# A change to a kernel

A Trainium2 kernel in raw Bass. Each change is traced through the code before it is run; then its result is given, and at the end why.

## The inputs

From the reference program:

~~~python
kernel_name = 'mk_adj_preln_d2_adj_128_8f1b4a'
~~~

The reference program's inputs, by name, type and shape:

~~~text
x: float32 [16, 1024, 128]
adj: float32 [1024, 1024]
L0_gnn_weight: float32 [128, 128]
L0_gnn_bias: float32 [128]
L1_gnn_w3_w: float32 [128, 256]
L1_gnn_w3_b: float32 [128]
L1_gnn_u3_w: float32 [128, 128]
L1_gnn_u3_b: float32 [128]
L1_gnn_w4_w: float32 [128, 256]
L1_gnn_w4_b: float32 [128]
L1_gnn_w5_w: float32 [128, 256]
L1_gnn_w5_b: float32 [128]
L1_gnn_u5_w: float32 [128, 128]
L1_gnn_u5_b: float32 [128]
~~~

## The kernel

This version passes the check below. Parts that the changes do not touch are left out, as marked.

~~~python
import concourse.bass as bass
from concourse import mybir
from contextlib import ExitStack
def gnn_kernel(nc, x, adj, w0, b0, w3, b3, u3, c3, w4, b4, w5, b5, u5, c5, out):
    F32 = mybir.dt.float32
    F32R = mybir.dt.float32r
    F16 = mybir.dt.float16
    I32 = mybir.dt.int32
    ACT = mybir.ActivationFunctionType
    ALU = mybir.AluOpType
    BATCHES, NODES, D = x.shape
    P = 128
    BLOCKS = NODES // P
    HALF = NODES // 2
    HB = BLOCKS // 2
    PAIRS = BATCHES // 2
    STEPS = 5
    HRS = 2 + 2 * STEPS
    LAST = HRS - 1
    QS = 2 * STEPS
# ... lines 21 to 30 stand in the diff
    x_dram = x.rearrange("n (p b) d -> n p (b d)", b=BLOCKS)
# ... lines 32 to 34 left out
    with ctx:
        def sb(name, shape, dt=F32):
            return ctx.enter_context(nc.sbuf_tensor(name, shape, dt))
# ... lines 38 to 41 left out
        def sem(name):
            return ctx.enter_context(nc.semaphore(name))
        adj_hi = sb("adj_hi", [P, BLOCKS, NODES], F16)
        adj_lo = sb("adj_lo", [P, BLOCKS, NODES], F16)
# ... lines 46 to 67 stand in the diff
        x_in = two("x_in", [P, BLOCKS, D])
        x1 = two("x1", [P, BLOCKS, D])
        y = two("y", [P, BLOCKS, D])
# ... lines 71 to 75 left out
        h16_hi = two("h16_hi", [P, NODES], F16)
        h16_lo = two("h16_lo", [P, NODES], F16)
# ... lines 78 to 81 left out
        rstd = two("rstd", [P, BLOCKS])
# ... lines 83 to 91 stand in the diff
        rh_lo = sb("rh_lo", [P, NODES], F16)
        cand = sb("cand", [P, NODES])
        w_in = cand[:, 0:6 * D].rearrange("p (k d) -> p k d", d=D)
        ps_m = [bank("ps_m0"), bank("ps_m1")]
        ps_v = [bank("ps_v0"), bank("ps_v1")]
# ... lines 97 to 113 stand in the diff
        bias_done = sem("bias_done")
        adjT_done = sem("adjT_done")
        adj_hi_done = sem("adj_hi_done")
        adj_lo_done = sem("adj_lo_done")
# ... lines 118 to 125 stand in the diff
        hu_done = sem("hu_done")
# ... lines 127 to 131 left out
        m_hi_done = sem("m_hi_done")
        h16_hi_done = sem("h16_hi_done")
        nh_hi_done = sem("nh_hi_done")
        hu_copied = sem("hu_copied")
        r_ready = sem("r_ready")
        z_ready = sem("z_ready")
# ... lines 138 to 144 stand in the diff
        m_lo_done = sem("m_lo_done")
        h16_lo_done = sem("h16_lo_done")
        nh_lo_done = sem("nh_lo_done")
        r_sum = sem("r_sum")
# ... lines 149 to 163 left out
        def cols(half):
            return slice(half * HALF, (half + 1) * HALF)
        def blks(half):
            return slice(half * HB, (half + 1) * HB)
        def flat(t, half):
            return t[:, blks(half), :].rearrange("p b d -> p (b d)")
# ... lines 170 to 186 left out
        def before_all(p):
            return type(p) is int and p == 0
# ... lines 189 to 192 left out
        def n_steps(p, j, i):
            return QS * p + (max(j - 2, 0) + 2 * i)
# ... lines 195 to 200 left out
        def moments(e, p, layer, slot):
            n, op = n_stats(p, layer, slot), moment_op[layer]
            c = MOMENT_OPS * n
            st, v, t, r, g = stats[slot], var_eps[slot], newton[slot], rstd[slot], gap[slot]
            def wait_apart(done):
                e.wait_ge(op, c + done)
                if e is nc.gpsimd:
                    e.sem_inc(moment_asked, 1)
            e.wait_ge(stats_done[layer], n + 1)
            e.tensor_tensor(mean[slot][:, :], st[:, :, 1], st[:, :, 4], op=ALU.add)
            e.tensor_tensor(g[:, :], st[:, :, 1], st[:, :, 4], op=ALU.subtract)
            e.tensor_tensor(v[:, :], st[:, :, 2], st[:, :, 5], op=ALU.add).then_inc(op, 1)
            e.wait_ge(op, c + 1)
            e.tensor_tensor(g[:, :], g[:, :], g[:, :], op=ALU.mult)
            e.tensor_scalar(mean[slot][:, :], mean[slot][:, :], -0.5, None, ALU.mult)
            e.tensor_scalar(v[:, :], v[:, :], 1.0 / D, EPS, ALU.mult, ALU.add).then_inc(op, 1)
            wait_apart(2)
            e.tensor_scalar(g[:, :], g[:, :], 0.25, None, ALU.mult).then_inc(op, 1)
            e.wait_ge(op, c + 3)
            e.tensor_tensor(v[:, :], v[:, :], g[:, :], op=ALU.add).then_inc(op, 1)
            wait_apart(4)
            e.tensor_scalar(r[:, :].bitcast(I32), v[:, :].bitcast(I32), -0.5, RSQRT_GUESS, ALU.mult, ALU.add)
            e.tensor_scalar(g[:, :], v[:, :], 0.5, None, ALU.mult).then_inc(op, 1)
            for k in range(NEWTON_STEPS):
                last_by = SCALE16 if k == NEWTON_STEPS - 1 else 1.0
                e.wait_ge(op, c + 4 * k + 5)
                e.tensor_tensor(t[:, :], r[:, :], r[:, :], op=ALU.mult).then_inc(op, 1)
                e.wait_ge(op, c + 4 * k + 6)
                if e is nc.vector:
                    e.scalar_tensor_tensor(out=t[:, :], in0=t[:, :], scalar=-last_by, in1=g[:, :],
                                           op0=ALU.mult, op1=ALU.mult).then_inc(op, 1)
                    e.wait_ge(op, c + 4 * k + 7)
                    e.scalar_tensor_tensor(out=r[:, :], in0=t[:, :], scalar=1.5 * last_by, in1=r[:, :],
                                           op0=ALU.add, op1=ALU.mult).then_inc(op, 2)
                    continue
                e.tensor_tensor(t[:, :], t[:, :], g[:, :], op=ALU.mult).then_inc(op, 1)
                wait_apart(4 * k + 7)
                e.tensor_scalar(t[:, :], t[:, :], -last_by, 1.5 * last_by, ALU.mult, ALU.add).then_inc(op, 1)
                e.wait_ge(op, c + 4 * k + 8)
                e.tensor_tensor(r[:, :], r[:, :], t[:, :], op=ALU.mult).then_inc(op, 1)
            e.wait_ge(op, c + MOMENT_OPS - 1)
            e.tensor_tensor(shift[slot][:, :], mean[slot][:, :], r[:, :], op=ALU.mult).then_inc(op, 1)
        block = ctx.enter_context(nc.Block())
        @block.sync
        def _(sp):
# ... lines 246 to 249 left out
            def store(p, slot):
                sp.wait_ge(out_ready, 2 * (2 * p + slot + 1))
                sp.dma_start(out_dram[bass.ds(2 * p + slot, 1), :, :].rearrange("n p f -> p (n f)"),
                             y[slot][:, :, :].rearrange("p b d -> p (b d)")).then_inc(stored[slot], 16)
            load_x(0, 0)
# ... lines 255 to 267 stand in the diff
                if turns(p, j):
# ... lines 269 to 276 stand in the diff
                                                   ).then_inc(turned[half], 16)
                if j == 2 and not after_all(p):
                    for slot in range(2):
                        sp.wait_ge(x1_ready, 2 * (2 * p + slot + 1))
# ... lines 281 to 287 left out
            for slot in range(2):
                sp.wait_ge(stored[slot], 16 * (PAIRS + 1))
        @block.gpsimd
        def _(pool):
            pool.memset(ones[:, :], 1.0)
            pool.memset(ident[:, :], 0.0).then_inc(ident_done, 1)
            pool.wait_ge(ident_done, 1)
# ... lines 295 to 302 stand in the diff
                    last = nc.gpsimd.tensor_scalar(y[slot][:, b, :], x_in[slot][:, b, :], rstd[slot][:, b:b + 1],
                                                   shift[slot][:, b:b + 1], ALU.mult, ALU.add)
                last.then_inc(y_layer0_ready, 1)
            def rest_first_h(p, slot):
                pool.wait_ge(h_hi_first_done, 2 * p + slot + 1)
                for half in range(2):
                    c = cols(half)
# ... lines 310 to 320 stand in the diff
                    rest_first_h(p, slot)
# ... lines 322 to 325 left out
        @block.tensor
# ... lines 327 to 333 stand in the diff
                        pe.wait_ge(adj_hi_done, 2 * (b - 3) + half + 1)
                        pe.wait_ge(adj_lo_done, 2 * (b - 3) + half + 1)
                    for k in range(HB):
                        last = nc.tensor.transpose(ps_adj[2 * (b % 3) + half][:, k * P:(k + 1) * P],
# ... lines 338 to 349 stand in the diff
            def big(p, j, i, half, blocks):
                slot = j % 2
                for k in blocks:
                    part = k // HB
                    if half == 0 and k % HB == 0 and j < 4:
# ... lines 355 to 381 stand in the diff
                    last = nc.tensor.transpose(ps_v[half][:, k * P:(k + 1) * P], h[slot][:, c:c + P], ident[:, :])
                last.then_inc(done, 1)
            def transpose_y(p, slot):
                pe.wait_ge(y0_ready, n_stats(p, 1, slot) + 1)
                pe.wait_ge(y1_ready, n_stats(p, 1, slot) + 1)
                for half in range(2):
                    for k in range(HB):
                        last = nc.tensor.transpose(ps_v[half][:, k * P:(k + 1) * P],
                                                   y[slot][:, half * HB + k, :], ident[:, :])
                    last.then_inc(yT_done, 1)
# ... lines 392 to 396 left out
            def half_round(p, j, i):
# ... lines 398 to 421 left out
                big(p, j, i, 0, range(cut, BLOCKS))
# ... lines 423 to 429 stand in the diff
                if j < 2:
                    if j == 1:
                        pe.wait_ge(l0_ready, 2 * n_l0(p, 1))
                    elif first:
                        pe.wait_ge(w_hi_done, 1)
                        pe.wait_ge(w_lo_done, 1)
                    else:
                        pe.wait_ge(z_sum, q)
                    for half in range(2):
                        pe.wait_ge(m_hi_done, 2 * g + half + 1)
# ... lines 440 to 474 left out
                else:
                    pe.wait_ge(cand_ready, 2 * q)
# ... lines 477 to 479 left out
            for half in range(2):
                pe.wait_ge(h_ready, 2 * QS * PAIRS - 1 + half)
# ... lines 482 to 510 stand in the diff
                act.wait_ge(y_layer0_ready, n_stats(p, 0, slot) + 1)
                round_y(slot, 0)
                round_y(slot, 1)
            def normalise1(p, slot):
# ... lines 515 to 520 left out
                last.then_inc(y0_ready, 1)
# ... lines 522 to 527 left out
            def round_first_h(p, j):
                act.wait_ge(y_copied, 2 * n_l0(p, j))
# ... lines 530 to 553 stand in the diff
            def half_round(p, j, i):
                slot, g, q = j % 2, n_all(p, j, i), n_steps(p, j, i)
                first, final = before_all(p) and j == 0, after_all(p)
                other = 1 - slot
                if j > 2 or (j == 0 and not first):
                    candidate(q - 1)
                if turns(p, j):
                    for half in range(2):
                        act.wait_ge(h_ready, 2 * (q - 1) + half + 1)
                        nc.scalar.activation(h16_hi[other][:, cols(half)], h[other][:, cols(half)], ACT.Copy
# ... lines 564 to 570 stand in the diff
                if j == 0 and not first:
# ... lines 572 to 581 left out
                if j in (1, 2):
                    for half in range(2):
                        act.wait_ge(yT_done, 2 * n_l0(p, other) + half + 1)
                        nc.scalar.activation(h[other][:, cols(half)], ps_v[half][:, :], ACT.Relu
                                             ).then_inc(y_copied, 1)
                if j < 2:
# ... lines 588 to 594 stand in the diff
                            act.wait_ge(z_sum, q)
# ... lines 596 to 609 left out
                for half in range(2):
                    c = cols(half)
                    act.wait_ge(rh_done, 2 * q + half + 1)
                    nc.scalar.activation(rh_hi[:, c], rh[:, c], ACT.Copy).then_inc(rh_hi_done, 1)
# ... lines 614 to 618 left out
            pair_schedule(act, half_round)
# ... lines 620 to 664 stand in the diff
                nc.vector.tensor_add(bias[:, BR:BR + 1], bias_in[:, 2:3], bias_in[:, 1:2])
                nc.vector.tensor_add(bias[:, BV:BV + 1], bias_in[:, 3:4], bias_in[:, 4:5])
# ... lines 667 to 680 stand in the diff
                if blocks[-1] == BLOCKS - 1:
                    last.then_inc(stats_done[layer], 1)
            def layernorm1(p, slot):
# ... lines 684 to 687 left out
                for b in range(HB, BLOCKS):
                    last = nc.vector.tensor_scalar(y[slot][:, b, :], x1[slot][:, b, :], rstd[slot][:, b:b + 1],
                                                   shift[slot][:, b:b + 1], ALU.mult, ALU.add)
                last.then_inc(y1_ready, 1)
            def split_y(n, slot):
                for half in range(2):
                    dve.wait_ge(nh_hi_done, 2 * n + half + 1)
# ... lines 695 to 707 stand in the diff
                    dve.wait_ge(cand_ready, 2 * q + half + 1)
                    nc.vector.scalar_tensor_tensor(out=cand[:, c], in0=cand[:, c], scalar=SCALE16, in1=h[slot][:, c],
                                                   op0=ALU.mult, op1=ALU.subtract).then_inc(diff_done, 1)
# ... lines 711 to 720 left out
            def rest_h16(slot, q):
                for half in range(2):
                    c = cols(half)
# ... lines 724 to 756 stand in the diff
                first, final = before_all(p) and j == 0, after_all(p)
                if j in (1, 2):
                    for half in range(2):
                        n = 2 * (n_l0(p, j) - 1) + half + 1
                        dve.wait_ge(h_done, n)
                        nc.vector.tensor_add(flat(x1[other], half), flat(x_in[other], half), ps_v[half][:, :]
                                             ).then_inc(x1_ready, 1)
# ... lines 764 to 783 stand in the diff
                    rest_turned_weights()
# ... lines 785 to 803 stand in the diff
                for half in range(2):
# ... lines 805 to 811 stand in the diff
                    split_y(4 * p + 4, other)
                for half in range(2):
                    c = cols(half)
                    dve.wait_ge(r_ready, 2 * q + half + 1)
                    nc.vector.tensor_mul(rh[:, c], rh[:, c], h[slot][:, c]).then_inc(rh_done, 1)
                for half in range(2):
                    c = cols(half)
                    dve.wait_ge(rh_hi_done, 2 * q + half + 1)
                    nc.vector.tensor_sub(rh_lo[:, c], rh[:, c], rh_hi[:, c]).then_inc(rh_lo_done, 1)
# ... lines 821 to 830 stand in the diff
# ... lines 831 to 856 left out
~~~

## The check

Each version is built for the chip and then run in the instruction-level simulator with its race detector on. The run must end, and the outputs must be finite and agree with the reference within bounds. A version can fail by a data race, a semaphore race, a deadlock, NaN or inf, wrong values, a read of memory that it has not written, or a refusal by the build. The simulator fills memory that was never written with NaN and refuses most reads of bytes that still belong to an earlier tile.

## Change 1, to the kernel above

~~~diff
--- before.py
+++ after.py
@@ -21,10 +21,11 @@
     AHEAD = 2
     EPS = 1e-5
     SCALE16 = 4096.0
-    SCALE16_EXP = 12
-    TOP_EXP = 13
+    TOP_EXP = 15
+    M_SCALE = 2.0 ** -26
+    M_EXP = TOP_EXP + 12 - 26 - TOP_EXP
     EXP_UNIT = float(1 << 23)
-    ADJ_LEAST, U_LEAST = 37.0, 107.0
+    LEAST_EXP = 37.0
     NEWTON_STEPS = 3
     MOMENT_OPS = 6 + 4 * NEWTON_STEPS
     RSQRT_GUESS = float(0x5F3759DF)
@@ -46,22 +47,24 @@
         adj_in = sb("adj_in", [P, BLOCKS, NODES])
         ident = sb("ident", [P, P])
         ones = sb("ones", [P, P])
-        row_max = sb("row_max", [P, BLOCKS])
-        row_exp = sb("row_exp", [P, BLOCKS], I32)
-        row_scale = sb("row_scale", [P, BLOCKS])
-        row_inv = sb("row_inv", [P, BLOCKS])
-        diag = sb("diag", [P, BLOCKS, P])
-        spread = sb("spread", [P, NODES])
+        block_max = sb("block_max", [P, BLOCKS])
+        tops = sb("tops", [P, 2])
+        top_diag = sb("top_diag", [P, 2, P])
+        top = sb("top", [P, 2])
+        top_exp = sb("top_exp", [P, 2], I32)
+        top_scale = sb("top_scale", [P, 2])
+        top_inv = sb("top_inv", [P, 2])
+        m_inv = sb("m_inv", [P, 1])
+        l0_inv = sb("l0_inv", [P, 1])
         L0, WZ, WR, WV, UZR, UV = range(6)
         w_raw = sb("w_raw", [P, 6, D])
-        w_hi = sb("w_hi", [P, 4, D], F32R)
-        w_lo = sb("w_lo", [P, 4, D], F32R)
-        u_hi = sb("u_hi", [P, 2, D], F16)
-        u_lo = sb("u_lo", [P, 2, D], F16)
-        u_max = sb("u_max", [P, 2])
-        u_exp = sb("u_exp", [P, 2], I32)
-        u_scale = sb("u_scale", [P, 2])
-        u_inv = sb("u_inv", [P, 2])
+        w_hi = sb("w_hi", [P, 6, D], F16)
+        w_lo = sb("w_lo", [P, 6, D], F16)
+        w_max = sb("w_max", [P, 5])
+        u5_max = sb("u5_max", [P, 1])
+        w_exp = sb("w_exp", [P, 4], I32)
+        w_scale = sb("w_scale", [P, 4])
+        w_inv = sb("w_inv", [P, 4])
         BZ, BR, BV, B0 = range(4)
         bias_in = sb("bias_in", [P, 6])
         bias = sb("bias", [P, 4])
@@ -83,9 +86,8 @@
         var_eps = two("var_eps", [P, BLOCKS])
         newton = two("newton", [P, BLOCKS])
         shift = two("shift", [P, BLOCKS])
-        m = sb("m", [P, NODES])
-        m_hi = sb("m_hi", [P, NODES], F32R)
-        m_lo = sb("m_lo", [P, NODES], F32R)
+        m_hi = sb("m_hi", [P, NODES], F16)
+        m_lo = sb("m_lo", [P, NODES], F16)
         hu = sb("hu", [P, NODES])
         rh = sb("rh", [P, NODES])
         rh_hi = sb("rh_hi", [P, NODES], F16)
@@ -97,17 +99,18 @@
         ps_u = [bank("ps_u0"), bank("ps_u1")]
         ps_r = [bank("ps_r0"), bank("ps_r1")]
         ps_adj = ps_r + ps_v + ps_u
+        w0_in = sem("w0_in")
         weights_in = sem("weights_in")
         biases_in = sem("biases_in")
         adj_in_done = [sem(f"adj_in_done{k}") for k in range(BLOCKS)]
         ident_done = sem("ident_done")
-        row_op = sem("row_op")
-        u_op = sem("u_op")
-        adj_scaled = sem("adj_scaled")
-        diag_done = sem("diag_done")
-        spread_done = sem("spread_done")
-        spread_ready = sem("spread_ready")
+        top_op = sem("top_op")
+        top_spread = sem("top_spread")
+        top_ready = sem("top_ready")
+        w_op = sem("w_op")
         w_sum = sem("w_sum")
+        w_maxed = sem("w_maxed")
+        w_scaled = sem("w_scaled")
         wT_done = sem("wT_done")
         w_hi_done = sem("w_hi_done")
         w_lo_done = sem("w_lo_done")
@@ -118,8 +121,8 @@
         x_loaded = [sem(f"x_loaded{s}") for s in range(2)]
         stored = [sem(f"stored{s}") for s in range(2)]
         turn_asked = sem("turn_asked")
-        turned_hi = [sem(f"turned_hi{k}") for k in range(2)]
-        turned_lo = [sem(f"turned_lo{k}") for k in range(2)]
+        turned_hi = [[sem(f"turned_hi{s}{k}") for k in range(2)] for s in range(2)]
+        turned_lo = [[sem(f"turned_lo{s}{k}") for k in range(2)] for s in range(2)]
         big_done = sem("big_done")
         h_done = sem("h_done")
         end_done = sem("end_done")
@@ -138,7 +141,6 @@
         rh_hi_done = sem("rh_hi_done")
         cand_ready = sem("cand_ready")
         h_hi_first_done = sem("h_hi_first_done")
-        m_ready = sem("m_ready")
         l0_ready = sem("l0_ready")
         y0_ready = sem("y0_ready")
         y_copied = sem("y_copied")
@@ -255,13 +257,6 @@
             for b in range(BLOCKS):
                 sp.dma_start(adj_in[:, b, :], adj_dram[b, :, :]).then_inc(adj_in_done[b], 16)
             load_x(0, 1)
-            for n, w in enumerate((w3, w4, w5)):
-                sp.dma_start(w_in[:, 2 * n:2 * n + 2, :], w.rearrange("o (a c) -> o a c", a=2)
-                             ).then_inc(weights_in, 16)
-            for k, w in ((UZR, u3), (UV, u5), (L0, w0)):
-                sp.dma_start(w_raw[:, k, :], w).then_inc(weights_in, 16)
-            for n, v in enumerate((b3, c3, b4, b5, c5, b0)):
-                sp.dma_start(bias_in[:, n:n + 1], v.rearrange("(d a) -> d a", a=1)).then_inc(biases_in, 16)
             for slot in range(2):
                 sp.sem_inc(stored[slot], 16)
             def half_round(p, j, i):
@@ -269,8 +264,8 @@
                     n, other = n_steps(p, j, i) - 1, 1 - j % 2
                     to_hi, to_lo = (nh_hi[other], nh_lo[other]) if 3 <= j < LAST else (n16_hi, n16_lo)
                     for half in range(2):
-                        for done, source, dest, turned in ((h16_hi_done, h16_hi[other], to_hi, turned_hi),
-                                                           (h16_lo_done, h16_lo[other], to_lo, turned_lo)):
+                        for done, source, dest, turned in ((h16_hi_done, h16_hi[other], to_hi, turned_hi[other]),
+                                                           (h16_lo_done, h16_lo[other], to_lo, turned_lo[other])):
                             sp.wait_ge(done, 2 * n + half + 1)
                             sp.sem_inc(turn_asked, 1)
                             sp.dma_start_transpose(dest[:, blks(half), :], source[:, cols(half)]
@@ -295,8 +290,7 @@
             pool.affine_select(out=ident[:, :], in_=ident[:, :], compare_op=ALU.not_equal, fill=1.0, base=0,
                                pattern=[[-1, P]], channel_multiplier=1).then_inc(ident_done, 1)
             def layernorm0(p, slot):
-                if not (before_all(p) and slot == 0):
-                    moments(nc.gpsimd, p, 0, slot)
+                moments(nc.gpsimd, p, 0, slot)
                 pool.wait_ge(moment_op[0], MOMENT_OPS * (n_stats(p, 0, slot) + 1))
                 pool.sem_inc(moment_asked, 1)
                 for b in range(BLOCKS):
@@ -310,11 +304,34 @@
                     last = nc.gpsimd.tensor_tensor(h16_lo[slot][:, c], h[slot][:, c], h16_hi[slot][:, c],
                                                    op=ALU.subtract)
                 last.then_inc(h_lo_first_done, 1)
+            def scale_weights():
+                Z, R, V, U = range(4)
+                pool.wait_ge(top_ready, 1)
+                pool.wait_ge(w_maxed, 1)
+                nc.gpsimd.tensor_scalar(u5_max[:, :], w_max[:, 4:5], 1.0 / SCALE16, None, ALU.mult)
+                nc.gpsimd.tensor_scalar(w_max[:, V:V + 1], w_max[:, V:V + 1], m_inv[:, :], 1.0, ALU.mult, ALU.mult
+                                        ).then_inc(w_op, 1)
+                pool.wait_ge(w_op, 1)
+                nc.gpsimd.tensor_scalar(w_max[:, V:V + 1], w_max[:, V:V + 1], u5_max[:, :], None, ALU.max
+                                        ).then_inc(w_op, 1)
+                pool.wait_ge(w_op, 2)
+                nc.gpsimd.tensor_scalar(w_exp[:, :], w_max[:, 0:4].bitcast(I32), 1.0 / EXP_UNIT, LEAST_EXP,
+                                        ALU.mult, ALU.max).then_inc(w_op, 1)
+                pool.wait_ge(w_op, 3)
+                nc.gpsimd.tensor_scalar(w_scale[:, :].bitcast(I32), w_exp[:, :], -EXP_UNIT,
+                                        (254 + TOP_EXP) * EXP_UNIT, ALU.mult, ALU.add)
+                nc.gpsimd.tensor_scalar(w_inv[:, :].bitcast(I32), w_exp[:, :], EXP_UNIT, -TOP_EXP * EXP_UNIT,
+                                        ALU.mult, ALU.add).then_inc(w_op, 1)
+                pool.wait_ge(w_op, 4)
+                nc.gpsimd.tensor_scalar(w_inv[:, Z:R + 1], w_inv[:, Z:R + 1], m_inv[:, :], 1.0, ALU.mult, ALU.mult)
+                nc.gpsimd.tensor_scalar(w_inv[:, U:U + 1], w_inv[:, U:U + 1], 1.0 / SCALE16, 1.0, ALU.mult, ALU.mult)
+                for w, by, also in ((WZ, Z, 1.0), (WR, R, 1.0), (WV, V, m_inv[:, :]), (UZR, U, 1.0),
+                                    (UV, V, 1.0 / SCALE16)):
+                    last = nc.gpsimd.tensor_scalar(w_raw[:, w, :], w_raw[:, w, :], w_scale[:, by:by + 1], also,
+                                                   ALU.mult, ALU.mult)
+                last.then_inc(w_scaled, 1)
             layernorm0(0, 0)
-            pool.wait_ge(row_op, 4 * BLOCKS)
-            nc.gpsimd.tensor_tensor(diag[:, :, :], ident[:, None, :].broadcast_to([P, BLOCKS, P]),
-                                    row_inv[:, :, None].broadcast_to([P, BLOCKS, P]), op=ALU.mult
-                                    ).then_inc(diag_done, 1)
+            scale_weights()
             layernorm0(0, 1)
             with pool.Fori(0, PAIRS - 1) as p:
                 for slot in range(2):
@@ -327,7 +344,7 @@
         def _(pe):
             pe.wait_ge(ident_done, 2)
             def transpose_adj(b):
-                pe.wait_ge(adj_scaled, b + 1)
+                pe.wait_ge(adj_in_done[b], 16)
                 source = adj_in[:, b, :].rearrange("p (q k) -> p k q", k=BLOCKS)
                 for half in range(2):
                     if b >= 3:
@@ -338,12 +355,17 @@
                                                    source[:, half * HB + k, :], ident[:, :])
                     last.then_inc(adjT_done, 1)
             def transpose_weights():
-                pe.wait_ge(w_sum, 1)
+                pe.wait_ge(w_scaled, 1)
                 for k in range(1, 6):
                     last = nc.tensor.transpose(ps_r[k // 5][:, (k - 1) % 4 * D:((k - 1) % 4 + 1) * D],
                                                w_raw[:, k, :], ident[:, :])
                 last.then_inc(wT_done, 1)
-            for b in range(BLOCKS - 2):
+            for b in range(3):
+                transpose_adj(b)
+            pe.wait_ge(top_op, 4)
+            nc.tensor.matmul(ps_m[0][:, 0:2 * P], ones[:, :], top_diag[:, :, :].rearrange("p k n -> p (k n)"),
+                             start=True, stop=True).then_inc(top_spread, 1)
+            for b in range(3, BLOCKS - 2):
                 transpose_adj(b)
             pe.wait_ge(adj_hi_done, BLOCKS)
             pe.wait_ge(adj_lo_done, BLOCKS)
@@ -355,27 +377,18 @@
                         pe.wait_ge(nh_hi_done, 2 * (4 * p + j) + part + 1)
                         pe.wait_ge(nh_lo_done, 2 * (4 * p + j) + part + 1)
                     elif half == 0 and k % HB == 0:
-                        pe.wait_ge(turned_hi[part], 16 * (n_steps(p, j, i) - 1))
-                        pe.wait_ge(turned_lo[part], 16 * (n_steps(p, j, i) - 1))
+                        pe.wait_ge(turned_hi[slot][part], 16 * (STEPS * p + ((j - 4) // 2 + i + 1)))
+                        pe.wait_ge(turned_lo[slot][part], 16 * (STEPS * p + ((j - 4) // 2 + i + 1)))
                     for n, (a, b) in enumerate(((nh_hi, adj_hi), (nh_hi, adj_lo), (nh_lo, adj_hi))):
                         last = nc.tensor.matmul(ps_m[half][:, :], a[slot][:, k, :], b[:, k, cols(half)],
                                                 start=(k == 0 and n == 0), stop=(k == BLOCKS - 1 and n == 2))
                 if blocks[-1] == BLOCKS - 1:
                     last.then_inc(big_done, 1)
-            def spread_rows():
-                pe.wait_ge(diag_done, 1)
-                for half in range(2):
-                    last = nc.tensor.matmul(ps_v[half][:, :], ones[:, :], flat(diag, half), start=True, stop=True)
-                last.then_inc(spread_done, 1)
-            def pair_product(bank_out, hi, lo, w, a_hi, a_lo, half, start, stop):
+            def product(bank_out, w, a_hi, a_lo, half, start=True, stop=True):
                 c = cols(half)
-                nc.tensor.matmul(bank_out[:, :], hi[:, w, :], a_hi[:, c], start=start, stop=False)
-                nc.tensor.matmul(bank_out[:, :], hi[:, w, :], a_lo[:, c], start=False, stop=False)
-                return nc.tensor.matmul(bank_out[:, :], lo[:, w, :], a_hi[:, c], start=False, stop=stop)
-            def product(bank_out, w, a_hi, a_lo, half, start=True, stop=True):
-                if w >= UZR:
-                    return pair_product(bank_out, u_hi, u_lo, w - UZR, a_hi, a_lo, half, start, stop)
-                return pair_product(bank_out, w_hi, w_lo, w, a_hi, a_lo, half, start, stop)
+                nc.tensor.matmul(bank_out[:, :], w_hi[:, w, :], a_hi[:, c], start=start, stop=False)
+                nc.tensor.matmul(bank_out[:, :], w_hi[:, w, :], a_lo[:, c], start=False, stop=False)
+                return nc.tensor.matmul(bank_out[:, :], w_lo[:, w, :], a_hi[:, c], start=False, stop=stop)
             def transpose_h(slot, half, done):
                 for k in range(HB):
                     c = (half * HB + k) * P
@@ -423,7 +436,6 @@
                 if first:
                     pe.wait_ge(adj_hi_done, 2 * BLOCKS)
                     pe.wait_ge(adj_lo_done, 2 * BLOCKS)
-                    spread_rows()
                 big(p, j, i, 1, range(BLOCKS))
                 if first:
                     transpose_weights()
@@ -482,29 +494,30 @@
                 transpose_h(1, half, end_done)
         @block.scalar
         def _(act):
+            act.dma_start(w_raw[:, L0, :], w0).then_inc(w0_in, 16)
             nc.scalar.preload_act_table(ACT.Sigmoid)
-            def scale_adj(b):
-                act.wait_ge(row_op, 4 * b + 3)
-                nc.scalar.activation(adj_in[:, b, :], adj_in[:, b, :], ACT.Identity,
-                                     scale=row_scale[:, b:b + 1]).then_inc(adj_scaled, 1)
+            act.wait_ge(adj_in_done[HB - 1], 16)
+            for n, w in enumerate((w3, w4, w5)):
+                act.dma_start(w_in[:, 2 * n:2 * n + 2, :], w.rearrange("o (a c) -> o a c", a=2)
+                              ).then_inc(weights_in, 16)
+            for k, w in ((UZR, u3), (UV, u5)):
+                act.dma_start(w_raw[:, k, :], w).then_inc(weights_in, 16)
+            for n, v in enumerate((b3, c3, b4, b5, c5, b0)):
+                act.dma_start(bias_in[:, n:n + 1], v.rearrange("(d a) -> d a", a=1)).then_inc(biases_in, 16)
             def round_adj(b):
                 for half in range(2):
                     act.wait_ge(adjT_done, 2 * b + half + 1)
                     nc.scalar.activation(adj_hi[:, blks(half), b * P:(b + 1) * P],
                                          ps_adj[2 * (b % 3) + half][:, :].rearrange("p (k q) -> p k q", q=P),
-                                         ACT.Copy).then_inc(adj_hi_done, 1)
+                                         ACT.Identity, scale=top_scale[:, 0:1]).then_inc(adj_hi_done, 1)
             def round_weights():
-                act.wait_ge(weights_in, 6 * 16)
-                nc.scalar.activation(w_hi[:, L0, :], w_raw[:, L0, :], ACT.Copy).then_inc(w_hi_done, 1)
+                act.wait_ge(w0_in, 16)
+                nc.scalar.activation(w_hi[:, L0, :], w_raw[:, L0, :], ACT.Identity, scale=top_scale[:, 1:2]
+                                     ).then_inc(w_hi_done, 1)
             def round_turned_weights():
                 act.wait_ge(wT_done, 1)
-                nc.scalar.activation(w_hi[:, 1:4, :].rearrange("p k d -> p (k d)"), ps_r[0][:, 0:3 * D], ACT.Copy)
-                nc.scalar.activation(u_hi[:, 0, :], ps_r[0][:, 3 * D:4 * D], ACT.Copy)
-                nc.scalar.activation(u_hi[:, 1, :], ps_r[1][:, 0:D], ACT.Copy).then_inc(w_hi_done, 1)
-            def copy_spread():
-                act.wait_ge(spread_done, 1)
-                for half in range(2):
-                    nc.scalar.activation(spread[:, cols(half)], ps_v[half][:, :], ACT.Copy).then_inc(spread_ready, 1)
+                nc.scalar.activation(w_hi[:, 1:5, :].rearrange("p k d -> p (k d)"), ps_r[0][:, :], ACT.Copy)
+                nc.scalar.activation(w_hi[:, 5, :], ps_r[1][:, 0:D], ACT.Copy).then_inc(w_hi_done, 1)
             def round_y(slot, half):
                 nc.scalar.activation(flat(nh_hi[slot], half), flat(y[slot], half), ACT.Relu).then_inc(nh_hi_done, 1)
             def round_y0(p, slot):
@@ -530,24 +543,21 @@
                 nc.scalar.activation(h16_hi[j - 1][:, :], h[j - 1][:, :], ACT.Copy
                                      ).then_inc(h_hi_first_done, 1)
             def round_m(g, half):
-                act.wait_ge(m_ready, 2 * g + half + 1)
-                nc.scalar.activation(m_hi[:, cols(half)], m[:, cols(half)], ACT.Copy).then_inc(m_hi_done, 1)
+                act.wait_ge(big_done, 2 * g + half + 1)
+                nc.scalar.activation(m_hi[:, cols(half)], ps_m[half][:, :], ACT.Copy, scale=M_SCALE
+                                     ).then_inc(m_hi_done, 1)
             def copy_hu(q):
                 for half in range(2):
                     act.wait_ge(hu_done, 2 * q + half + 1)
                     nc.scalar.activation(hu[:, cols(half)], ps_u[half][:, :], ACT.Identity,
-                                         scale=u_inv[:, 0:1]).then_inc(hu_copied, 1)
+                                         scale=w_inv[:, 3:4]).then_inc(hu_copied, 1)
             def candidate(q):
                 for half in range(2):
                     act.wait_ge(v_done, 2 * q + half + 1)
                     nc.scalar.activation(cand[:, cols(half)], ps_v[half][:, :], ACT.Tanh,
-                                         bias=bias[:, BV:BV + 1], scale=u_inv[:, 1:2]).then_inc(cand_ready, 1)
-            scale_adj(0)
-            scale_adj(1)
-            round_adj(0)
-            for b in range(1, BLOCKS):
-                if b + 1 < BLOCKS:
-                    scale_adj(b + 1)
+                                         bias=bias[:, BV:BV + 1], scale=w_inv[:, 2:3]).then_inc(cand_ready, 1)
+            act.wait_ge(top_ready, 1)
+            for b in range(BLOCKS):
                 round_adj(b)
                 if b == HB - 1:
                     round_y0(0, 0)
@@ -564,7 +574,6 @@
                                              ).then_inc(h16_hi_done, 1)
                 if first:
                     round_weights()
-                    copy_spread()
                 round_m(g, 0)
                 if j in (1, 2):
                     normalise1(p, other)
@@ -588,7 +597,7 @@
                     for half in range(2):
                         act.wait_ge(l0_done, 2 * n_l0(p, j) + half + 1)
                         nc.scalar.activation(h[slot][:, cols(half)], ps_u[half][:, :], ACT.Identity,
-                                             bias=bias[:, B0:B0 + 1]).then_inc(l0_ready, 1)
+                                             bias=bias[:, B0:B0 + 1], scale=l0_inv[:, :]).then_inc(l0_ready, 1)
                     if j == 1:
                         round_first_h(p, j)
                         if not before_all(p):
@@ -620,45 +629,54 @@
             candidate(QS * PAIRS - 1)
         @block.vector
         def _(dve):
-            def row_power(b):
-                c = 4 * b
-                part = slice(b, b + 1)
+            def block_top(b):
                 dve.wait_ge(adj_in_done[b], 16)
-                nc.vector.tensor_reduce(row_max[:, part], adj_in[:, b, :], axis=mybir.AxisListType.X, op=ALU.max,
-                                        apply_absolute_value=True).then_inc(row_op, 1)
-                dve.wait_ge(row_op, c + 1)
-                nc.vector.tensor_scalar(row_exp[:, part], row_max[:, part].bitcast(I32), 1.0 / EXP_UNIT, ADJ_LEAST,
-                                        ALU.mult, ALU.max).then_inc(row_op, 1)
-                dve.wait_ge(row_op, c + 2)
-                nc.vector.tensor_scalar(row_scale[:, part].bitcast(I32), row_exp[:, part], -EXP_UNIT,
-                                        (254 + TOP_EXP) * EXP_UNIT, ALU.mult, ALU.add).then_inc(row_op, 1)
-                nc.vector.tensor_scalar(row_inv[:, part].bitcast(I32), row_exp[:, part], EXP_UNIT,
-                                        -(TOP_EXP + SCALE16_EXP) * EXP_UNIT, ALU.mult, ALU.add).then_inc(row_op, 1)
+                last = nc.vector.tensor_reduce(block_max[:, b:b + 1], adj_in[:, b, :], axis=mybir.AxisListType.X,
+                                               op=ALU.max, apply_absolute_value=True)
+                if b == BLOCKS - 1:
+                    last.then_inc(top_op, 1)
+            def top_factors():
+                dve.wait_ge(w0_in, 16)
+                nc.vector.tensor_reduce(tops[:, 1:2], w_raw[:, L0, :], axis=mybir.AxisListType.X, op=ALU.max,
+                                        apply_absolute_value=True)
+                dve.wait_ge(top_op, 1)
+                nc.vector.tensor_reduce(tops[:, 0:1], block_max[:, :], axis=mybir.AxisListType.X, op=ALU.max
+                                        ).then_inc(top_op, 1)
+                dve.wait_ge(top_op, 2)
+                dve.wait_ge(ident_done, 2)
+                for k in range(2):
+                    nc.vector.tensor_scalar(top_diag[:, k, :], ident[:, :], tops[:, k:k + 1], None, ALU.mult
+                                            ).then_inc(top_op, 1)
+                dve.wait_ge(top_spread, 1)
+                nc.vector.tensor_reduce(top[:, :], ps_m[0][:, 0:2 * P].rearrange("p (k n) -> p k n", k=2),
+                                        axis=mybir.AxisListType.X, op=ALU.max).then_inc(top_op, 1)
+                dve.wait_ge(top_op, 5)
+                nc.vector.tensor_scalar(top_exp[:, :], top[:, :].bitcast(I32), 1.0 / EXP_UNIT, LEAST_EXP,
+                                        ALU.mult, ALU.max).then_inc(top_op, 1)
+                dve.wait_ge(top_op, 6)
+                nc.vector.tensor_scalar(top_inv[:, :].bitcast(I32), top_exp[:, :], EXP_UNIT, -TOP_EXP * EXP_UNIT,
+                                        ALU.mult, ALU.add).then_inc(top_op, 1)
+                nc.vector.tensor_scalar(top_scale[:, :].bitcast(I32), top_exp[:, :], -EXP_UNIT,
+                                        (254 + TOP_EXP) * EXP_UNIT, ALU.mult, ALU.add)
+                dve.wait_ge(top_op, 7)
+                nc.vector.tensor_scalar(m_inv[:, :], top_inv[:, 0:1], 2.0 ** -M_EXP, None, ALU.mult)
+                nc.vector.tensor_scalar(l0_inv[:, :], top_inv[:, 0:1], 2.0 ** -M_EXP, top_inv[:, 1:2],
+                                        ALU.mult, ALU.mult).then_inc(top_ready, 1)
             def rest_adj(b):
                 for half in range(2):
                     dve.wait_ge(adj_hi_done, 2 * b + half + 1)
                     part = (slice(None), blks(half), slice(b * P, (b + 1) * P))
-                    nc.vector.tensor_sub(adj_lo[part], ps_adj[2 * (b % 3) + half][:, :].rearrange(
-                        "p (k q) -> p k q", q=P), adj_hi[part]).then_inc(adj_lo_done, 1)
+                    nc.vector.scalar_tensor_tensor(
+                        out=adj_lo[part], in0=ps_adj[2 * (b % 3) + half][:, :].rearrange("p (k q) -> p k q", q=P),
+                        scalar=top_scale[:, 0:1], in1=adj_hi[part], op0=ALU.mult, op1=ALU.subtract
+                        ).then_inc(adj_lo_done, 1)
             def sum_weights():
-                dve.wait_ge(weights_in, 6 * 16)
+                dve.wait_ge(weights_in, 5 * 16)
                 nc.vector.tensor_add(w_raw[:, WZ:WV + 1, :], w_in[:, 0:6:2, :], w_in[:, 1:6:2, :]
-                                     ).then_inc(u_op, 1)
-                nc.vector.tensor_reduce(u_max[:, :], w_raw[:, UZR:UV + 1, :], axis=mybir.AxisListType.X, op=ALU.max,
-                                        apply_absolute_value=True).then_inc(u_op, 1)
-                dve.wait_ge(u_op, 2)
-                nc.vector.tensor_scalar(u_exp[:, :], u_max[:, :].bitcast(I32), 1.0 / EXP_UNIT, U_LEAST,
-                                        ALU.mult, ALU.max).then_inc(u_op, 1)
-                dve.wait_ge(u_op, 3)
-                nc.vector.tensor_scalar(u_scale[:, :].bitcast(I32), u_exp[:, :], -EXP_UNIT,
-                                        (254 + TOP_EXP) * EXP_UNIT, ALU.mult, ALU.add).then_inc(u_op, 1)
-                nc.vector.tensor_scalar(u_inv[:, :].bitcast(I32), u_exp[:, :], EXP_UNIT,
-                                        -(TOP_EXP + SCALE16_EXP) * EXP_UNIT, ALU.mult, ALU.add).then_inc(u_op, 1)
-                dve.wait_ge(u_op, 5)
-                nc.vector.tensor_scalar(w_raw[:, UZR, :], w_raw[:, UZR, :], u_scale[:, 0:1], None, ALU.mult)
-                nc.vector.tensor_scalar(w_raw[:, UV, :], w_raw[:, UV, :], u_scale[:, 1:2], None, ALU.mult)
-                nc.vector.tensor_scalar(w_raw[:, WV, :], w_raw[:, WV, :], u_scale[:, 1:2], SCALE16,
-                                        ALU.mult, ALU.mult).then_inc(w_sum, 1)
+                                     ).then_inc(w_sum, 1)
+                dve.wait_ge(w_sum, 1)
+                nc.vector.tensor_reduce(w_max[:, :], w_raw[:, WZ:UV + 1, :], axis=mybir.AxisListType.X, op=ALU.max,
+                                        apply_absolute_value=True).then_inc(w_maxed, 1)
             def sum_biases():
                 dve.wait_ge(biases_in, 6 * 16)
                 nc.vector.tensor_add(bias[:, BZ:BZ + 1], bias_in[:, 0:1], bias_in[:, 1:2])
@@ -667,14 +685,14 @@
                 nc.vector.tensor_copy(bias[:, B0:B0 + 1], bias_in[:, 5:6]).then_inc(bias_done, 1)
             def rest_weights():
                 dve.wait_ge(w_hi_done, 1)
-                nc.vector.tensor_sub(w_lo[:, L0, :], w_raw[:, L0, :], w_hi[:, L0, :].bitcast(F32)
-                                     ).then_inc(w_lo_done, 1)
+                nc.vector.scalar_tensor_tensor(out=w_lo[:, L0, :], in0=w_raw[:, L0, :], scalar=top_scale[:, 1:2],
+                                               in1=w_hi[:, L0, :], op0=ALU.mult, op1=ALU.subtract
+                                               ).then_inc(w_lo_done, 1)
             def rest_turned_weights():
                 dve.wait_ge(w_hi_done, 2)
-                nc.vector.tensor_sub(w_lo[:, 1:4, :].rearrange("p k d -> p (k d)"), ps_r[0][:, 0:3 * D],
-                                     w_hi[:, 1:4, :].rearrange("p k d -> p (k d)").bitcast(F32))
-                nc.vector.tensor_sub(u_lo[:, 0, :], ps_r[0][:, 3 * D:4 * D], u_hi[:, 0, :])
-                nc.vector.tensor_sub(u_lo[:, 1, :], ps_r[1][:, 0:D], u_hi[:, 1, :]).then_inc(w_lo_done, 1)
+                nc.vector.tensor_sub(w_lo[:, 1:5, :].rearrange("p k d -> p (k d)"), ps_r[0][:, :],
+                                     w_hi[:, 1:5, :].rearrange("p k d -> p (k d)"))
+                nc.vector.tensor_sub(w_lo[:, 5, :], ps_r[1][:, 0:D], w_hi[:, 5, :]).then_inc(w_lo_done, 1)
             def statistics(layer, slot, blocks=range(BLOCKS)):
                 for b in blocks:
                     last = nc.vector.bn_stats(stats[slot][:, b, :], (x_in, x1)[layer][slot][:, b, :])
@@ -695,13 +713,11 @@
                     nc.vector.scalar_tensor_tensor(out=flat(nh_lo[slot], half), in0=flat(y[slot], half),
                                                    scalar=0.0, in1=flat(nh_hi[slot], half),
                                                    op0=ALU.max, op1=ALU.subtract).then_inc(nh_lo_done, 1)
-            def take_m(g, half):
-                dve.wait_ge(big_done, 2 * g + half + 1)
-                nc.vector.tensor_mul(m[:, cols(half)], ps_m[half][:, :], spread[:, cols(half)]).then_inc(m_ready, 1)
             def rest_m(g, half):
                 dve.wait_ge(m_hi_done, 2 * g + half + 1)
-                nc.vector.tensor_sub(m_lo[:, cols(half)], m[:, cols(half)], m_hi[:, cols(half)].bitcast(F32)
-                                     ).then_inc(m_lo_done, 1)
+                nc.vector.scalar_tensor_tensor(out=m_lo[:, cols(half)], in0=ps_m[half][:, :], scalar=M_SCALE,
+                                               in1=m_hi[:, cols(half)], op0=ALU.mult, op1=ALU.subtract
+                                               ).then_inc(m_lo_done, 1)
             def new_state_begin(slot, q):
                 for half in range(2):
                     c = cols(half)
@@ -724,33 +740,31 @@
                     dve.wait_ge(h16_hi_done, 2 * q + half + 1)
                     nc.vector.tensor_sub(h16_lo[slot][:, c], h[slot][:, c], h16_hi[slot][:, c]
                                          ).then_inc(h16_lo_done, 1)
-            def output(n, slot, q):
-                for half in range(2):
-                    dve.wait_ge(turned_lo[half], 16 * (q + 1))
+            def output(n, slot, pairs):
+                for half in range(2):
+                    dve.wait_ge(turned_lo[slot][half], 16 * STEPS * pairs)
                     nc.vector.scalar_tensor_tensor(out=flat(y[slot], half), in0=flat(n16_lo, half),
                                                    scalar=1.0 / SCALE16, in1=flat(x1[slot], half),
                                                    op0=ALU.mult, op1=ALU.add).then_inc(out_lo_ready, 1)
                 for half in range(2):
-                    dve.wait_ge(turned_hi[half], 16 * (q + 1))
+                    dve.wait_ge(turned_hi[slot][half], 16 * STEPS * pairs)
                     dve.wait_ge(out_lo_ready, 2 * n + half + 1)
                     nc.vector.scalar_tensor_tensor(out=flat(y[slot], half), in0=flat(n16_hi, half),
                                                    scalar=1.0 / SCALE16, in1=flat(y[slot], half),
                                                    op0=ALU.mult, op1=ALU.add).then_inc(out_ready, 1)
             dve.wait_ge(x_loaded[0], 16)
             statistics(0, 0)
-            moments(nc.vector, 0, 0, 0)
-            row_power(0)
-            row_power(1)
             for b in range(BLOCKS):
-                if b + 2 < BLOCKS:
-                    row_power(b + 2)
+                block_top(b)
+            top_factors()
+            for b in range(BLOCKS):
                 rest_adj(b)
                 if b == HB - 1:
                     split_y(0, 0)
                 if b == BLOCKS - 3:
+                    sum_weights()
                     dve.wait_ge(x_loaded[1], 16)
                     statistics(0, 1)
-                    sum_weights()
             def half_round(p, j, i):
                 slot, g, q = j % 2, n_all(p, j, i), n_steps(p, j, i)
                 other = 1 - slot
@@ -764,20 +778,15 @@
                         dve.wait_ge(x1_ready, n)
                         statistics(1, other, range(half * HB, (half + 1) * HB))
                     layernorm1(p, other)
-                    take_m(g, 0)
                     rest_m(g, 0)
-                    take_m(g, 1)
                     rest_m(g, 1)
                     if j == 1:
                         split_y(4 * p + 2, other)
                         if not before_all(p):
-                            output(2 * p - 1, 1, q - 1)
+                            output(2 * p - 1, 1, p)
                 elif first:
-                    dve.wait_ge(spread_ready, 2)
-                    take_m(g, 0)
                     rest_weights()
                     rest_m(g, 0)
-                    take_m(g, 1)
                     rest_m(g, 1)
                     split_y(1, 1)
                     sum_biases()
@@ -785,19 +794,15 @@
                 elif j == 0:
                     new_state_begin(1, q - 1)
                     new_state_end(1, q - 1)
-                    take_m(g, 0)
                     rest_h16(1, q - 1)
                     rest_m(g, 0)
                     split_y(4 * p + 1, 1)
-                    take_m(g, 1)
                     rest_m(g, 1)
                 else:
                     new_state_begin(other, q - 1)
                     new_state_end(other, q - 1)
-                    take_m(g, 0)
                     rest_h16(other, q - 1)
                     rest_m(g, 0)
-                    take_m(g, 1)
                     rest_m(g, 1)
                 if j < 2:
                     return
@@ -805,7 +810,8 @@
                     c = cols(half)
                     dve.wait_ge(hu_copied, 2 * q + half + 1)
                     dve.wait_ge(r_done, 2 * q + half + 1)
-                    nc.vector.tensor_add(rh[:, c], ps_r[half][:, :], hu[:, c]).then_inc(r_sum, 1)
+                    nc.vector.scalar_tensor_tensor(out=rh[:, c], in0=ps_r[half][:, :], scalar=w_inv[:, 1:2],
+                                                   in1=hu[:, c], op0=ALU.mult, op1=ALU.add).then_inc(r_sum, 1)
                 if j == 2:
                     split_y(4 * p + 3, other)
                 if j == LAST and not final:
@@ -821,10 +827,12 @@
                 dve.wait_ge(z_done, 2 * (q + 1))
                 for half in range(2):
                     c = cols(half)
-                    last = nc.vector.tensor_add(z[slot][:, c], ps_u[half][:, :], hu[:, c])
+                    last = nc.vector.scalar_tensor_tensor(out=z[slot][:, c], in0=ps_u[half][:, :],
+                                                          scalar=w_inv[:, 0:1], in1=hu[:, c],
+                                                          op0=ALU.mult, op1=ALU.add)
                 last.then_inc(z_sum, 1)
                 if j == LAST:
-                    output(2 * p, 0, q - 1)
+                    output(2 * p, 0, p + 1)
                 if j in (3, LAST - 1) and not final:
                     dve.wait_ge(x_loaded[slot], 16 * (p + 2))
                     statistics(0, slot)
~~~

### Trace

1. The hunks, in order.
- Constants: TOP_EXP 13→15, M_SCALE 2^-26, M_EXP = 15+12-26-15 = -14, one LEAST_EXP.
- Buffers: row_*, diag, spread, u_* and m go. block_max, tops, top_*, m_inv, l0_inv, w_max, u5_max and w_exp/scale/inv come. w_hi/w_lo and m_hi/m_lo become F16.
- Semaphores: seven go, including m_ready and spread_ready. w0_in, top_op, top_spread, top_ready, w_op, w_maxed and w_scaled come. turned_* splits per slot.
- SP: weight loads leave, and transposes signal the slot's semaphore.
- Pool: moments(0,0) moves here, and scale_weights is added.
- PE: raw adj transposes, a top spread into ps_m[0], new turned counts, an F16 product.
- ACT: weight loads, scaled rounding, m_hi straight from ps_m.
- DVE: global maximum, scaled residues, rest_m from ps_m, output waits.

2. Does the preamble cycle? DVE runs statistics(0,0), then eight block_tops (top_op=1 on the last). It waits w0_in, whose DMA is ACT's first instruction. tops give top_op=2, and the two diagonals give 3 and 4. PE transposes b=0..2 into six different banks with no wait beyond ident_done and adj_in_done, then `pe.wait_ge(top_op, 4)`, and the matmul gives top_spread=1. DVE reduces (5), takes top_exp (6) and top_inv (7), then gives top_ready. ACT waits adj_in_done[3], issues loads, waits top_ready, then runs round_adj. Nothing in that chain needs a later ACT step, so there is no cycle.

3. Are writes without an increment ordered? tops[:,1:2] has none, but the following reduce increments top_op to 2 and both diagonals wait for 2. VectorE is strict FIFO, so the later completion covers the earlier write. top_scale and m_inv precede l0_inv, which gives top_ready. DVE reads top_scale in rest_adj after adj_hi_done, which ACT gives after top_ready.

4. The borrowed bank ps_m[0]: PE writes columns 0..255 (1 KiB, within one bank) and DVE reads it after top_spread. The first big follows `pe.wait_ge(adj_hi_done, BLOCKS)`, and ACT can give that only after top_ready, which is past the DVE read. No conflict. `ones` is set before ident's memset on Pool, and ident_done covers it.

5. The rest of startup. Pool's layernorm0(0,0) needs only stats_done, then releases y. ACT at b=3 runs round_y0 on that y, and DVE at b=3 runs split_y. At b=5 DVE runs sum_weights, waiting `5 * 16` = 80: three w_in loads plus two w_raw loads is 80. w_maxed frees Pool's scale_weights. statistics(0,1) follows on DVE, then layernorm0(0,1) on Pool. PE waits w_scaled only after its first bigs. Pool waits on PE here only through DVE, for work that PE issues before that wait, so this ends too.

6. scale_weights: w_op goes 1, 2, 3, 4, each waited before its result is read. u5_max has no increment, but the next Pool instruction has. Each Q7 core works through its own partitions in order, so w_op=1 implies u5_max is written. w_scale precedes w_inv, which gives 4. Every operand is SBUF, so no PSUM reaches GpSimd. Two pointer scalars together are both fp32, meeting the Trainium skill's rule on shared dtype. Moments put `e.sem_inc(moment_asked, 1)` between a Pool wait and a tensor_scalar; here none is put. Is one needed? Those waits can carry a loop value, while these are constants. The printed lines do not show a rule, so some doubt over a build refusal remains.

7. Algebra. Adj scale S = 2^(142-e), and nh carries 4096, so stored m = m·S·2^12·2^-26 = m·S·2^-14. m_inv = top_inv·2^14 = 2^14/S, the exact inverse. WV·w_scale·m_inv times stored m gives w_scale·WV·m. UV/4096 times rh·4096 matches, undone by w_inv[:,2:3]. Z and R inverses get m_inv, and U gets 1/4096. Columns of w_max run WZ, WR, WV, UZR, UV, so 3 is U and 4 is u5. Factors are per raw row, which after the transpose is the output partition where w_inv is applied. L0 is not transposed, and its factor is global (top_scale[:,1:2]), undone by l0_inv. This is consistent.

8. Does F16 overflow? With round-to-nearest, mantissas above 1.5 go up one exponent, so scaled tops stay below 1.5·2^15 = 49152. With truncation only mantissas of about 1.9995 and up would pass 65520. Stored m is at most about (row sum/max)·|y|·4, a few thousand at most for ordinary layer-normalised inputs with 1024 nodes. In the small direction the residue reaches 2^-24, enough for the pair. No inf is expected.

9. ps_m without take_m: ACT reads ps_m on big_done 2g+half+1, and DVE reads it only after m_hi_done, so the two never meet in the bank. PE's next write must follow m_lo_done. The product's m_lo operand is used in half_round g, and its wait stands in left-out lines. Any PE round issuing that product must wait for m_lo first, and the next round's big follows on the same queue. Can ACT overwrite m_hi early? big_done of g+1 comes after the products of g, and TensorE completes matmuls in program order; m_lo_done precedes those products, so DVE's m_hi read is over as well.

10. Turned counts. Slot 0 turns at j=3,5,7,9,11, five per pair. Readers at j=4,6,8,10 wait 5p+1..5p+4 (times 16), and output at j=11 waits 16·5·(p+1). Slot 1 turns at j=4,6,8,10 and at the next pair's j=0; readers at j=5,7,9,11 wait 5p+1..5p+4. Output at j=1 of pair p waits 16·5·p, all turns of pairs before. The final slot 1 goes through `transpose_h(1, half, end_done)`, not through turned. The counts match.

11. Weight banks: ps_r[0] takes four 128-column transposes, 512 columns, one bank; ps_r[1] takes the fifth. Adjacency use of ps_r ends with adj_hi_done/adj_lo_done = 16, awaited before transpose_weights. w_lo comes on DVE after w_hi_done 2. w_in aliases cand, whose first writer, candidate, follows w_scaled and so the sum.

12. Space falls: m, diag and spread alone return 12 KiB per partition. The semaphore total grows by four.

13. Forecast: a pass. The riskiest new access is DVE's second read of ps_m in rest_m, closed by `dve.wait_ge(m_hi_done, 2 * g + half + 1)` against ACT and by the m_lo product on PE's queue against the next big. Remaining doubt is the Pool waits in step 6, and left-out PE lines.

Verdict before the run: it passes the check (chance of passing: 79 in 100).

### Result

The version passed the check. It also gave the right result on a Trainium2 chip.

## Why change 1 passed

A near version failed with a semaphore race:

~~~text
SemaphoreRace: SP (I-144) increments semaphore 132:turned_hi1 from 16 to 32 and is not ordered after PE (I-1286)'s wait for it >= 16, which can be met by SP (I-113) (incremented it to 16) and also by this update: on hardware the wait may pass after either.
~~~

From that version to this one:

~~~diff
--- before.py
+++ after.py
@@ -122,6 +122,6 @@
         stored = [sem(f"stored{s}") for s in range(2)]
         turn_asked = sem("turn_asked")
-        turned_hi = [sem(f"turned_hi{k}") for k in range(2)]
-        turned_lo = [sem(f"turned_lo{k}") for k in range(2)]
+        turned_hi = [[sem(f"turned_hi{s}{k}") for k in range(2)] for s in range(2)]
+        turned_lo = [[sem(f"turned_lo{s}{k}") for k in range(2)] for s in range(2)]
         big_done = sem("big_done")
         h_done = sem("h_done")
@@ -265,6 +265,6 @@
                     to_hi, to_lo = (nh_hi[other], nh_lo[other]) if 3 <= j < LAST else (n16_hi, n16_lo)
                     for half in range(2):
-                        for done, source, dest, turned in ((h16_hi_done, h16_hi[other], to_hi, turned_hi),
-                                                           (h16_lo_done, h16_lo[other], to_lo, turned_lo)):
+                        for done, source, dest, turned in ((h16_hi_done, h16_hi[other], to_hi, turned_hi[other]),
+                                                           (h16_lo_done, h16_lo[other], to_lo, turned_lo[other])):
                             sp.wait_ge(done, 2 * n + half + 1)
                             sp.sem_inc(turn_asked, 1)
@@ -378,6 +378,6 @@
                         pe.wait_ge(nh_lo_done, 2 * (4 * p + j) + part + 1)
                     elif half == 0 and k % HB == 0:
-                        pe.wait_ge(turned_hi[part], 16 * (n_steps(p, j, i) - 1))
-                        pe.wait_ge(turned_lo[part], 16 * (n_steps(p, j, i) - 1))
+                        pe.wait_ge(turned_hi[slot][part], 16 * (STEPS * p + ((j - 4) // 2 + i + 1)))
+                        pe.wait_ge(turned_lo[slot][part], 16 * (STEPS * p + ((j - 4) // 2 + i + 1)))
                     for n, (a, b) in enumerate(((nh_hi, adj_hi), (nh_hi, adj_lo), (nh_lo, adj_hi))):
                         last = nc.tensor.matmul(ps_m[half][:, :], a[slot][:, k, :], b[:, k, cols(half)],
@@ -741,12 +741,12 @@
                     nc.vector.tensor_sub(h16_lo[slot][:, c], h[slot][:, c], h16_hi[slot][:, c]
                                          ).then_inc(h16_lo_done, 1)
-            def output(n, slot, q):
-                for half in range(2):
-                    dve.wait_ge(turned_lo[half], 16 * (q + 1))
+            def output(n, slot, pairs):
+                for half in range(2):
+                    dve.wait_ge(turned_lo[slot][half], 16 * STEPS * pairs)
                     nc.vector.scalar_tensor_tensor(out=flat(y[slot], half), in0=flat(n16_lo, half),
                                                    scalar=1.0 / SCALE16, in1=flat(x1[slot], half),
                                                    op0=ALU.mult, op1=ALU.add).then_inc(out_lo_ready, 1)
                 for half in range(2):
-                    dve.wait_ge(turned_hi[half], 16 * (q + 1))
+                    dve.wait_ge(turned_hi[slot][half], 16 * STEPS * pairs)
                     dve.wait_ge(out_lo_ready, 2 * n + half + 1)
                     nc.vector.scalar_tensor_tensor(out=flat(y[slot], half), in0=flat(n16_hi, half),
@@ -784,5 +784,5 @@
                         split_y(4 * p + 2, other)
                         if not before_all(p):
-                            output(2 * p - 1, 1, q - 1)
+                            output(2 * p - 1, 1, p)
                 elif first:
                     rest_weights()
@@ -833,5 +833,5 @@
                 last.then_inc(z_sum, 1)
                 if j == LAST:
-                    output(2 * p, 0, q - 1)
+                    output(2 * p, 0, p + 1)
                 if j in (3, LAST - 1) and not final:
                     dve.wait_ge(x_loaded[slot], 16 * (p + 2))
~~~

The easiest place to break was the completion count of the transposing DMAs. In the near version both slots' turns shared one `turned_hi` and one `turned_lo` semaphore per half. The message names it: SP I-144 raises `turned_hi1` from 16 to 32 and is not ordered after PE I-1286's wait for 16, which I-113 or this update can meet. A DMA's 16 arrives in parts, so with two transfers in flight the later one's increments can fill the earlier one's count; the DMA skill page states this and advises one semaphore per in-flight slot.

This version signals `turned_hi[other]` and `turned_lo[other]`, and PE waits on `turned_hi[slot][part]` for `16 * (STEPS * p + ((j - 4) // 2 + i + 1))`. Slot 0 turns at j=3, 5, 7, 9, 11; the readers at j=4, 6, 8, 10 want 1 to 4 turns of pair 0. Consecutive turns now alternate semaphores. The next turn on the same one needs that slot's next `h16_hi_done`, which comes from a new state computed after PE's product with the earlier turn. So likely each wait has one set of increments that can meet it. `output` follows with `16 * STEPS * pairs`: slot 0's fifth turn with p + 1, slot 1's with p.

The trace in hindsight. The forecast was right. Step 10 came nearest: it recounted the per-slot turns correctly, five per pair, but ended at "The counts match" and did not ask whether a later turn's increments could meet an earlier wait, which is the reason for the split. Step 13 named the `ps_m` read in `rest_m` as the riskiest access; that one does close against ACT by `m_hi_done`.

The result settles the doubt in steps 6 and 13 over Pool waits without `sem_inc(moment_asked, 1)`: the build accepted them. Step 9 rested partly on the left-out PE wait for `m_lo_done`, and step 8 on an estimate of ordinary inputs; the pass supports both for the tested inputs only.

To carry over. When DMA completions are counted on a semaphore, check not only that the totals match each wait but that the next transfer on that semaphore cannot start until the wait has passed or the increments that it counts have all arrived; where nothing else orders them, alternating buffers whose transfers are waited for one at a time need a semaphore each. The kernel before the change shared `turned_hi` and `turned_lo` between the slots and passed.
